# A change to a kernel

A Trainium2 kernel in raw Bass. Each change is traced through the code before it is run; then its result is given, and at the end why.

## The inputs

From the reference program:

~~~python
kernel_name = 'mk_decoder_preln_d1_seqx_r4_a886c4'
~~~

The reference program's inputs, by name, type and shape:

~~~text
x: float32 [4, 1024, 256]
ctx_1024: float32 [4, 77, 256]
L0_attn_WQ: float32 [256, 256]
L0_attn_WK: float32 [256, 256]
L0_attn_WO: float32 [256, 256]
L0_attn_Winv: float32 [256, 256]
L0_attn_U_b: float32 [256, 64]
L0_attn_V_b: float32 [256, 64]
L0_attn_W_b: float32 [256, 64]
L0_attn_bias_b: float32 [256]
L0_attn_U_t: float32 [256, 64]
L0_attn_V_t: float32 [256, 64]
L0_attn_W_t: float32 [256, 64]
L0_attn_X_t: float32 [256, 64]
L0_attn_bias_t: float32 [256]
L0_attn_alpha_bi: float32 []
L0_attn_alpha_tri: float32 []
L0_xattn_q_w: float32 [256, 256]
L0_xattn_k_w: float32 [256, 256]
L0_xattn_norm_w: float32 [256]
L0_xattn_gate_w: float32 [256, 256]
L0_xattn_gate_b: float32 [256]
L0_ffn_w_gate: float32 [704, 256]
L0_ffn_w_up: float32 [704, 256]
L0_ffn_w_down: float32 [256, 704]
~~~

## The kernel

This version passes the check below. Parts that the changes do not touch are left out, as marked.

~~~python
from contextlib import ExitStack
import concourse.bass as bass
from concourse import mybir
F32 = mybir.dt.float32
F32R = mybir.dt.float32r
BF16 = mybir.dt.bfloat16
I32 = mybir.dt.int32
ALU = mybir.AluOpType
ACT = mybir.ActivationFunctionType
AX = mybir.AxisListType
P = 128
LN_EPS = 1e-5
# ... lines 13 to 21 left out
def decoder_layer(nc, x, ctx_in, WQ, WK, WO, Winv, U_b, V_b, W_b, bias_b, U_t, V_t, W_t, X_t, bias_t,
                  alpha_bi, alpha_tri, q_w, k_w, norm_w, gate_w, gate_b, w_gate, w_up, w_down, out):
    B, S, D = x.shape
    C = ctx_in.shape[1]
    R = U_b.shape[1]
    I = w_gate.shape[0]
    KD = D // P
    TPB = S // P
    NT = B * TPB
# ... lines 31 to 37 left out
    CTX0 = P - C
    PAD = C % 2
    OWN = PAD + C
    SCALE = float(D) ** -0.5
    assert D == 2 * P and HTOK == 512 and R == 64 and CH <= 512 and C <= P and CH % QBLOCK == 0
# ... lines 43 to 48 left out
    with ExitStack() as ctx:
# ... lines 50 to 70 left out
        ctx_rows = sb("ctx_rows", [C, B, D])
        out_w1 = sb("out_w1", [P, D])
        out_w2 = sb("out_w2", [R + 1, D])
        ctx_keys = sb("ctx_keys", [P, KD, B * C])
# ... lines 75 to 91 left out
        keys_h, keys_l = (sb(n, [P, KD, OWN + S], F32R) for n in ("keys_h", "keys_l"))
# ... lines 93 to 112 left out
        RPB = RAW // B
# ... lines 114 to 118 left out
        assert RAW <= 9 * KD * D and RPB % QBLOCK == 0 and RAW % B == 0
# ... lines 120 to 136 left out
        vwb, ub2, inner, ut, vt, wt, xt, ut2, ctxT = rooms(prob_flat, 2 * R, 2 * R, 2 * R, R, R, R, R, R + 1, B * C)
        def over(t, *shape):
# ... lines 139 to 143 left out
            elif len(t.shape) == 4:
# ... lines 145 to 158 left out
        ps = ctx.enter_context(nc.psum_tensor("ps", [P, 8, 512], F32))
# ... lines 160 to 167 left out
        s_st1, s_mv1, s_rs1, s_xn, s_t1, s_xnT = (sem(n) for n in ("st1", "mv1", "rs1", "xn_ready", "t1", "xnT_ready"))
# ... lines 169 to 187 left out
        s_xnTl, s_nTl, s_tTl, s_ck, s_ckl = (sem(n) for n in ("xnT_low", "nT_low", "keys_low", "ctx_keys_high", "ctx_keys_low"))
# ... lines 189 to 196 left out
        def _(sp):
# ... lines 198 to 215 left out
            for b in range(1, B):
# ... lines 217 to 223 left out
            with sp.Fori(0, NT) as n:
# ... lines 225 to 228 left out
        def _(pool):
            g = nc.gpsimd
            steps = [0]
            g.sem_inc(s_v, START)
            def after(ins):
                ins.then_inc(s_pc, 1)
                steps[0] += 1
                pool.wait_ge(s_pc, steps[0])
            after(g.memset(ident[:], 0.0))
            after(g.affine_select(out=ident[:], in_=ident[:], compare_op=ALU.not_equal, fill=1.0, base=0,
                                  pattern=[[-1, P]], channel_multiplier=1))
            after(g.tensor_copy(ident16[:], ident[:]))
            after(g.memset(causal[:], 0.0))
            after(g.affine_select(out=causal[:], in_=causal[:], compare_op=ALU.is_ge, fill=MASKED, base=0,
                                  pattern=[[-1, P]], channel_multiplier=1))
            for k, value in enumerate((LN_EPS, RMS_EPS, -0.5, 0.5, -1.0)):
                after(g.memset(powers[:, k, :], value))
            after(g.memset(ones[:], 1.0))
            after(g.iota(tok[:], pattern=[[P, TPB]], base=1, channel_multiplier=1))
            after(g.iota(pos, pattern=[[1, S]], base=1, channel_multiplier=0))
            pool.wait_ge(s_pc, steps[0])
            g.sem_inc(s_const, 1)
# ... lines 251 to 256 stand in the diff
                g.tensor_tensor(shift1[:, c], mv[:, c, 0], powers[:, 4, 0:HALF], ALU.mult).then_inc(s_sh, 1)
                pool.wait_ge(s_sh, q + 1)
                g.tensor_tensor(shift1[:, c], shift1[:, c], rstd1[:, c], ALU.mult).then_inc(s_rs1, 1)
            def factors_half(b, h):
                q = b * 2 + h
                c = slice(h * HALF, (h + 1) * HALF)
                pool.wait_ge(s_mv2, q + 1)
                var = mv2[:, c, 1]
                seq = [
                    (sm[:, 0, c], var, powers[:, 0, 0:HALF], ALU.add),
                    (sm[:, 1, c], sm[:, 0, c], powers[:, 2, 0:HALF], ALU.pow),
                    (sm[:, 2, c], sm[:, 1, c], sm[:, 1, c], ALU.mult),
                    (sm[:, 3, c], sm[:, 2, c], var, ALU.mult),
                    (sm[:, 4, c], sm[:, 3, c], powers[:, 1, 0:HALF], ALU.add),
                    (sm[:, 5, c], sm[:, 4, c], powers[:, 2, 0:HALF], ALU.pow),
                    (sm[:, 6, c], sm[:, 4, c], powers[:, 3, 0:HALF], ALU.pow),
                    (sm[:, 7, c], sm[:, 1, c], sm[:, 5, c], ALU.mult),
                    (sm[:, 8, c], mv2[:, c, 0], powers[:, 4, 0:HALF], ALU.mult),
                    (sm[:, 9, c], sm[:, 8, c], sm[:, 1, c], ALU.mult),
                ]
                for k, (o, a, w, op) in enumerate(seq):
# ... lines 278 to 293 left out
            def wait_apart(col, sem_, value):
                pool.wait_ge(sem_, value)
                g.tensor_tensor(pool_carrier[:, col:col + 1], powers[:, 0, 0:1], powers[:, 1, 0:1], ALU.add)
            def raw_part(b):
                part = raw[:, bass.ds(b * RPB, RPB)] if not isinstance(b, int) else raw[:, b * RPB:(b + 1) * RPB]
                return part, part.rearrange("p (b k) -> p b k", k=QBLOCK)
            def raw_scaled(b):
                part, blk = raw_part(b)
                wait_apart(0, s_wsc, b + 1)
                g.tensor_tensor(blk, blk, wsc[:, 3, :].unsqueeze(2).broadcast_to([P, RBLK, QBLOCK]),
                                ALU.mult).then_inc(s_wy, 1)
            def raw_rounded(b):
                part, blk = raw_part(b)
                wait_apart(1, s_wm, b + 1)
                g.tensor_tensor(part, part, wm[:], ALU.add).then_inc(s_ws, 1)
                wait_apart(2, s_ws, b * 2 + 1)
                g.tensor_tensor(part, part, wm[:], ALU.subtract).then_inc(s_ws, 1)
                wait_apart(3, s_ws, b * 2 + 2)
                g.tensor_tensor(blk, blk, wsc[:, 1, :].unsqueeze(2).broadcast_to([P, RBLK, QBLOCK]),
                                ALU.mult).then_inc(s_wq, 1)
            def rstd3_part(part):
                c = slice(0, NT - TPB) if part == 0 else slice(NT - TPB, NT)
                pool.wait_ge(s_mv3, c.stop)
# ... lines 317 to 328 stand in the diff
                    rstd3_part(0)
                raw_scaled(b)
                if more:
                    factors_half(b + 1, 0)
# ... lines 333 to 347 stand in the diff
                g.tensor_tensor(xy, xy, xm, ALU.add).then_inc(s_xa, 1)
                pool.wait_ge(s_xa, m + 1)
                g.tensor_tensor(xy, xy, xm, ALU.subtract).then_inc(s_xr, 1)
                pool.wait_ge(s_xr, m + 1)
                if not (isinstance(m, int) and m == 0):
                    pool.wait_ge(s_t3, m)
                g.tensor_tensor(xq.rearrange("p (b k) -> p b k", k=QBLOCK), xy.rearrange("p (b k) -> p b k", k=QBLOCK),
                                xs[:, 1, :].unsqueeze(2).broadcast_to([P, XB, QBLOCK]), ALU.mult).then_inc(s_xq, 1)
            def round_h(n):
                pool.wait_ge(s_hm, n + 1)
                if not (isinstance(n, int) and n == 0):
                    pool.wait_ge(s_hq, n)
                g.tensor_tensor(ht, hy, hm, ALU.add).then_inc(s_ht, 1)
                pool.wait_ge(s_ht, n + 1)
                g.tensor_tensor(ht, ht, hm, ALU.subtract).then_inc(s_hr, 1)
            for m in range(4):
                round_x(m)
            round_h(0)
            rstd3_part(1)
            with pool.Fori(1, NT - 3) as n:
                round_x(n + 3)
                round_h(n)
# ... lines 370 to 372 left out
        def _(act):
# ... lines 374 to 382 left out
            def nT_pair(b, j):
                act.wait_ge(s_t2, START + b * 4 + (j + 1))
                a.activation(nT_h[:, :, j * 2 * P:(j + 1) * 2 * P],
                             ps[:, T2_BANK[j], :].rearrange("p (k n) -> p k n", k=KD), ACT.Copy).then_inc(s_nT, 1)
            def keys_half(b, h):
                for m in range(KD):
                    act.wait_ge(s_tt, b * 4 + (h * 2 + m + 1))
                    a.activation(keys_h[:, m, OWN + h * HTOK:OWN + (h + 1) * HTOK], ps[:, TT_BANK[h] + m, :],
                                 ACT.Copy).then_inc(s_tT, 1)
            def ctx_keys_batch(b):
                act.wait_ge(s_t2, START + b * 4 + 1)
                carry()
                a.activation(keys_h[:, :, PAD:OWN], ctx_keys[:, :, bass.ds(b * C, C)], ACT.Copy).then_inc(s_ck, 1)
# ... lines 396 to 400 left out
            def xn_half(b, q, h):
                act.wait_ge(s_rs1, q + 1)
# ... lines 403 to 408 left out
                last.then_inc(s_xn, 1)
            def hid_half(b, h):
                q = b * 2 + h
                act.wait_ge(s_fac, q + 1)
                if not (isinstance(b, int) and b == 0):
# ... lines 414 to 430 left out
            def turn_tile(b, i):
                if i >= 2:
                    act.wait_ge(s_pv, START + b * TPB + (i - 1))
                for c, blocks in enumerate(chunks[i]):
# ... lines 435 to 437 left out
                    if m0 == 0:
                        a.activation(probT[0:C, i % 2, 0, :], ps[0:C, bank, 0:P], ACT.Copy)
                        last = a.activation(probT[:, i % 2, 1:m, :], ps[:, bank, P:m * P], ACT.Copy)
                    else:
                        last = a.activation(probT[:, i % 2, m0:m0 + m, :], ps[:, bank, 0:m * P], ACT.Copy)
                    last.then_inc(s_pT, 1)
            def w_high(t):
                act.wait_ge(s_wt, t + 1)
                a.activation((wg_h, wu_h)[t // KD][:, t % KD, :].rearrange("p (c n) -> p c n", c=2),
                             ps[:, 6:8, 0:CH], ACT.Copy).then_inc(s_wT, 1)
            def wd_copy(t):
                act.wait_ge(s_wt, 2 * KD + (t + 1))
                bank = 6 + t % 2
                if 2 * t + 2 < KI:
                    last = a.activation(wdT[:, 2 * t:2 * t + 2, :], ps[:, bank, :], ACT.Copy)
                else:
                    a.activation(wdT[:, KI - 2, :], ps[:, bank, 0:D], ACT.Copy)
                    last = a.activation(wdT[0:ILAST, KI - 1, :], ps[0:ILAST, bank, D:2 * D], ACT.Copy)
                last.then_inc(s_wT, 1)
            def norm3(m, u):
                fixed = isinstance(m, int)
                act.wait_ge(s_neg, 1 if fixed and m < NT - TPB else 2)
                if not (fixed and m < 2):
# ... lines 461 to 467 stand in the diff
                    if 1 <= i <= TPB:
                        turn_tile(b, i - 1)
                    if more and i in (2, 5):
                        xnT_half(b * 2 + (2 + i // 5), i // 5)
                    if i == 0:
                        nT_pair(b, 2)
                        nT_pair(b, 3)
                    for t in GATES[i]:
                        gate_tile(b, t)
                    if i == 1:
                        keys_half(b, 1)
                    if i == 3:
                        hid_half(b, 1)
                    if more:
                        if i in (1, 4):
                            xn_half(b + 1, b * 2 + (2 + i // 4), i // 4)
                        if i == 6:
                            hid_half(b + 1, 0)
                        if i == TPB:
                            nT_pair(b + 1, 0)
                            nT_pair(b + 1, 1)
                            ctx_keys_batch(b + 1)
                            keys_half(b + 1, 0)
                    else:
                        if 3 <= i < 3 + 2 * KD:
                            w_high(i - 3)
                        if i == 7:
                            norm3(0, 0)
                            norm3(1, 1)
                            wd_copy(0)
                            wd_copy(1)
                        if i == 8:
                            wd_copy(2)
            xn_half(0, 0, 0)
            xnT_half(0, 0)
            act.wait_ge(w_in[1], 16 * 5)
            a.activation(proj_h[:, :, 5 * R:6 * R], xt[:], ACT.Copy)
            act.wait_ge(prep_mm, 2)
            for m in range(KD):
                a.activation(proj_h[:, m, 0:5 * R], ps[:, m, 0:5 * R], ACT.Copy)
                last = a.activation(proj_h[:, m, 6 * R:7 * R], ps[:, m, 5 * R:6 * R], ACT.Copy)
            last.then_inc(prep_ev, 1)
            act.wait_ge(prep_mm, 3)
            a.activation(woT, ps[:, 2, :].rearrange("p (j n) -> p j n", j=KD), ACT.Copy).then_inc(prep_ev, 1)
            act.wait_ge(prep_mm, 4)
            a.activation(out_w1[:], ps[:, 2, 0:D], ACT.Copy)
            a.activation(out_w2[:], ps[0:R + 1, 2, D:2 * D], ACT.Copy).then_inc(prep_ev, 1)
            xn_half(0, 1, 1)
            act.wait_ge(prep_mm, 6)
            a.activation(gwT_h, ps[:, 3, :].rearrange("p (j n) -> p j n", j=KD), ACT.Copy).then_inc(prep_ev, 1)
            act.wait_ge(prep_mm, 7)
            for k in range(KD):
# ... lines 520 to 525 stand in the diff
            last.then_inc(prep_ev, 1)
            act.wait_ge(prep_ev, 6)
# ... lines 528 to 539 stand in the diff
                a.activation(xq_h[:, u, :, :], ps[:, 4, 0:KD * P].rearrange("p (k n) -> p k n", k=KD),
                             ACT.Copy).then_inc(s_xqT, 1)
            def down_turn(n):
                act.wait_ge(s_th2, n + 1)
                act.wait_ge(s_dn, START + n)
                a.activation(hqT[:, 0:4, :], ps[:, 5, :].rearrange("p (k n) -> p k n", n=P), ACT.Copy)
                a.activation(hqT[:, 4, :], ps[:, 6, 0:P], ACT.Copy)
                a.activation(hqT[0:ILAST, 5, :], ps[0:ILAST, 6, P:2 * P], ACT.Copy).then_inc(s_hqT, 1)
            def silu(n, c, first=False):
                act.wait_ge(s_gu, n * 2 + (c + 1))
                if not first:
                    act.wait_ge(s_h, n * 2 - (1 - c))
                a.activation(sg[:, c * CH:(c + 1) * CH], ps[:, c, 0:CH], ACT.Silu).then_inc(s_sg, 1)
            def step(n, u, done=2, left=4):
                if left >= 1:
                    x_high(n + 1, 1 - u)
                silu(n, 1, first=(done == 0))
                if left >= 4:
                    norm3(n + 4, u)
                if done >= 2:
                    down_turn(n - 2)
                if left >= 1:
# ... lines 562 to 568 left out
            with act.Fori(0, NT // 2 - 4) as pr:
# ... lines 570 to 576 left out
        def _(pe):
# ... lines 578 to 616 left out
                last.then_inc(prep_mm, 1)
            def make_att_w():
                for m in range(KD):
                    for k in range(KD):
                        last = mm(ps[:, 5, m * D:(m + 1) * D], kw[:, k, m * P:(m + 1) * P], qw[:, k, :],
                                  start=(k == 0), stop=(k == KD - 1))
                last.then_inc(prep_mm, 1)
            def turn_ctx():
                pe.wait_ge(w_in[4], 16)
                pe.wait_ge(prep_v, 5)
                for k in range(KD):
                    for b in range(B):
                        last = turn(ps[:, 4 + k, b * C:(b + 1) * C], ctx_rows[:, b, k * P:(k + 1) * P], ident[0:C, 0:C])
                last.then_inc(prep_mm, 1)
            def make_ctx_keys():
                pe.wait_ge(prep_ev, 5)
                for m in range(KD):
                    for k in range(KD):
                        last = mm(ps[:, 4 + m, 0:B * C], att_wT[:, k, m * P:(m + 1) * P], ctxT[:, k, :],
                                  start=(k == 0), stop=(k == KD - 1))
                last.then_inc(prep_mm, 1)
            def t1_half(b, q, h):
                pe.wait_ge(s_xn, q + 1)
                if h:
                    pe.wait_ge(s_x1, b * TPB + HALF)
                elif not isinstance(q, int):
                    pe.wait_ge(s_tTl, q * 2)
                for j in range(2):
                    for k in range(KD):
                        for t in range(2):
                            last = turn(ps[:, 6 + j, (k * 2 + t) * P:(k * 2 + t + 1) * P],
                                        xn[:, j * 2 + t, k * P:(k + 1) * P], ident[:])
                    last.then_inc(s_t1, 1)
            def proj_tiles(q, ts):
                for t in ts:
                    if t == 0:
                        pe.wait_ge(s_xnTl, q * 2 + 2)
                    if t >= 2:
                        pe.wait_ge(s_used, q * 4 + (t - 1))
                    m = R if t == 3 else P
                    for k in range(KD):
                        c = slice(t * P, t * P + m)
                        last = mm_parts(ps[0:m, 6 + t % 2, :], (proj_h[:, k, c], proj_l[:, k, c]),
                                        (xnT_h[:, k, :], xnT_l[:, k, :]), start=(k == 0), stop=(k == KD - 1))
                    last.then_inc(s_proj, 1)
            def y_half(b, h):
                pe.wait_ge(s_tri, b * 2 + (h + 1))
                if h == 0:
                    pe.wait_ge(s_used, b * 8 + 4)
                else:
                    pe.wait_ge(s_used, b * 8 + 8)
# ... lines 668 to 698 left out
            def logits_tile(b, i):
                if i == 0:
                    pe.wait_ge(s_tTl, b * 4 + 2)
                    pe.wait_ge(s_ckl, b + 1)
# ... lines 703 to 710 left out
                for lo in [v for v in (CTX0 - PAD, 512, 1024) if v < L]:
                    hi = min(L, (lo // 512 + 1) * 512)
                    diag = hi == L
                    t = slice(lo - CTX0 + PAD, hi - CTX0 + PAD)
                    for k in range(KD):
                        last = mm_parts(flat[:, lo:hi], (nT_h[:, k, q], nT_l[:, k, q]), (keys_h[:, k, t], keys_l[:, k, t]),
# ... lines 717 to 721 left out
            def turn_tile(b, i):
                pe.wait_ge(s_exp, START + b * TPB + (i + 1))
                for c, blocks in enumerate(chunks[i]):
# ... lines 725 to 727 left out
                    for s_, m in enumerate(blocks):
                        if m == 0:
                            last = turn(ps[0:C, 3 + k % 2, 0:P], prob[:, i % 2, CTX0:P], ident[:])
# ... lines 731 to 733 left out
            def pv_tile(b, i):
# ... lines 735 to 740 left out
                mm(ps[:, 5, 0:D], probT[0:C, i % 2, 0, :], crow, start=True, stop=False)
# ... lines 742 to 744 left out
            def turn_w(t):
                src, k = (wg_r, wu_r)[t // KD], t % KD
                pe.wait_ge(s_wq, 2 if t < KD else 3)
                if t == 0:
                    pe.wait_ge(s_tTl, B * 4)
# ... lines 750 to 757 left out
                                    ident[CH - lo:rows_, CH - lo:rows_])
                    else:
                        bank, off = (6, lo) if hi <= CH else (7, lo - CH)
                        last = turn(ps[:, bank, off:off + rows_], src[0:rows_, r, k * P:(k + 1) * P],
                                    ident[0:rows_, 0:rows_])
                last.then_inc(s_wt, 1)
            def turn_wd(t):
                pe.wait_ge(s_wq, B)
                pe.wait_ge(s_wlo, 2 * KD)
                if t == 2:
                    pe.wait_ge(s_wT, 2 * KD + 1)
                for v in range(2):
                    kt = 2 * t + v
                    cols = P if kt < KI - 1 else ILAST
                    for r in range(KD):
                        last = turn(ps[0:cols, 6 + t % 2, v * D + r * P:v * D + (r + 1) * P],
                                    wd_r[:, r, kt * P:kt * P + cols], ident[:])
                last.then_inc(s_wt, 1)
            def x_turn(m, first=False):
                pe.wait_ge(s_xq, m + 1)
                if not first:
                    pe.wait_ge(s_lo, m)
# ... lines 780 to 786 stand in the diff
                    if more and i == 5:
                        y_half(b + 1, 0)
                    if 1 <= i <= TPB:
                        turn_tile(b, i - 1)
                    if more:
                        if i == 4:
                            proj_tiles(b * 2 + 2, (2, 3))
                        if i == 7:
                            proj_tiles(b * 2 + 3, (2, 3))
                        if i == TPB:
                            y_half(b + 1, 1)
                            t2_pair(b + 1, 0)
                            t2_pair(b + 1, 1)
                    if i == 0:
                        t2_pair(b, 2)
                        t2_pair(b, 3)
                    for t in GATES[i]:
                        gate_tile(b, t)
                    if i == 1:
                        tt_half(b, 1)
                    if more and i == 6:
                        proj_tiles(b * 2 + 3, (0, 1))
                    if not more and i == TPB + 1:
                        pe.wait_ge(s_pT, START + B * CPB)
# ... lines 811 to 813 left out
                    if more:
                        if i == 2:
                            t1_half(b + 1, b * 2 + 2, 0)
                        if i == 3:
                            proj_tiles(b * 2 + 2, (0, 1))
# ... lines 819 to 824 left out
                            turn_w(i - 3)
                        if i == 7:
                            turn_wd(0)
                            turn_wd(1)
                        if i == 8:
                            turn_wd(2)
            make_inner()
            pe.wait_ge(s_const, 1)
            t1_half(0, 0, 0)
            make_proj_w()
            pe.wait_ge(w_in[2], 16 * 7)
            turn_weight(2, wo)
            pe.wait_ge(prep_v, 2)
            proj_tiles(0, (0, 1))
            make_out_w()
            proj_tiles(0, (2,))
            pe.wait_ge(w_in[3], 16 * 6)
            make_att_w()
            proj_tiles(0, (3,))
            turn_weight(3, gw)
            pe.wait_ge(prep_ev, 3)
            y_half(0, 0)
# ... lines 847 to 864 stand in the diff
                if not first:
                    pe.wait_ge(s_h, n * 2 - (1 - c))
                cols = slice(c * CH, (c + 1) * CH)
                for bank, wh, wl in ((c, wg_h, wg_l), (2 + c, wu_h, wu_l)):
                    for k in range(KD):
                        mm(ps[:, bank, 0:CH], xq_h[:, u, k, :], wh[:, k, cols], start=(k == 0), stop=False)
                        mm(ps[:, bank, 0:CH], xq_h[:, u, k, :], wl[:, k, cols], start=False, stop=False)
                        last = mm(ps[:, bank, 0:CH], xq_l[:, u, k, :], wh[:, k, cols], start=False,
                                  stop=(k == KD - 1))
                last.then_inc(s_gu, 1)
            def h_turn(n, first=False):
                pe.wait_ge(s_hq, n + 1)
                if not first:
                    pe.wait_ge(s_hqT, START + n)
                for k in range(KI):
                    cols = P if k < KI - 1 else ILAST
                    last = turn(ps[0:cols, 5 + k // 4, (k % 4) * P:(k % 4 + 1) * P], hq[:, k * P:k * P + cols], ident[:])
                last.then_inc(s_th2, 1)
            def down(n):
                pe.wait_ge(s_hqT, START + n + 1)
                pe.wait_ge(s_y3, START + n)
                for k in range(KI):
# ... lines 887 to 901 left out
            gate_up(0, 0, 0, first=True)
            for n in range(4):
                if n == 2:
                    pe.wait_ge(s_wT, 2 * KD + 3)
                step(n, n % 2, done=n)
            with pe.Fori(0, NT // 2 - 4) as pr:
                step(pr * 2 + 4, 0)
                step(pr * 2 + 5, 1)
            for n in range(NT - 4, NT):
                step(n, n % 2, last=(n == NT - 1))
            for n in range(NT - 2, NT):
                h_turn(n)
                down(n)
        @block.vector
        def _(ve):
            v = nc.vector
            for s_ in (s_d, s_y3):
                v.sem_inc(s_, START)
            carried = [0]
            def wait_apart(sem_, value):
                ve.wait_ge(sem_, value)
                v.memset(carrier[:, carried[0]:carried[0] + 1], 0.0)
# ... lines 924 to 929 stand in the diff
                last.then_inc(s_st1, 1)
                wait_apart(s_st1, q + 1)
                for i in range(c0, c0 + HALF):
                    last = v.bn_aggr(mv[:, i, :], st[:, i, :])
                last.then_inc(s_mv1, 1)
            def low(o, whole, high):
                return v.tensor_tensor(o, whole, high.bitcast(F32), ALU.subtract)
            def xnT_low(q):
                for j in range(2):
                    c = slice(j * 2 * P, (j + 1) * 2 * P)
                    ve.wait_ge(s_xnT, q * 2 + (j + 1))
                    low(xnT_l[:, :, c], ps[:, 6 + j, :].rearrange("p (k n) -> p k n", k=KD),
                        xnT_h[:, :, c]).then_inc(s_xnTl, 1)
            def nT_low(b, pairs):
                for j in pairs:
                    c = slice(j * 2 * P, (j + 1) * 2 * P)
                    ve.wait_ge(s_nT, b * 4 + (j + 1))
                    low(nT_l[:, :, c], ps[:, T2_BANK[j], :].rearrange("p (k n) -> p k n", k=KD),
                        nT_h[:, :, c]).then_inc(s_nTl, 1)
            def keys_low(b, h):
                c = slice(OWN + h * HTOK, OWN + (h + 1) * HTOK)
                for m in range(KD):
                    ve.wait_ge(s_tT, b * 4 + (h * 2 + m + 1))
                    low(keys_l[:, m, c], ps[:, TT_BANK[h] + m, :], keys_h[:, m, c]).then_inc(s_tTl, 1)
            def ctx_keys_low(b):
                ve.wait_ge(s_ck, b + 1)
                part = ctx_keys[:, :, 0:C] if isinstance(b, int) else ctx_keys[:, :, bass.ds(b * C, C)]
                low(keys_l[:, :, PAD:OWN], part, keys_h[:, :, PAD:OWN]).then_inc(s_ckl, 1)
            def scan(q, h, o, bank, k):
                ve.wait_ge(s_proj, q * 4 + k)
                start = o[:, HTOK - 1:HTOK] if h else 0.0
                v.tensor_tensor_scan(o[:, :], ones[:].broadcast_to([P, HTOK]), ps[:, bank, :], start, ALU.mult,
                                     ALU.add).then_inc(s_used, 1)
            def bi_half(b, q, h):
                scan(q, h, scanA, 6, 1)
                ve.wait_ge(s_proj, q * 4 + 2)
                ve.wait_ge(s_used, q * 4 + 1)
                ve.wait_ge(s_y, b * TPB)
                v.tensor_tensor(bi[:, h * HTOK:(h + 1) * HTOK], scanA[:], ps[:, 7, :], ALU.mult).then_inc(s_used, 1)
            def tri_half(q, h):
                c = slice(h * HTOK, (h + 1) * HTOK)
                scan(q, h, scanDE, 6, 3)
                ve.wait_ge(s_proj, q * 4 + 4)
                ve.wait_ge(s_used, q * 4 + 3)
                v.tensor_tensor(zE[:], scanDE[R:2 * R, :], inv_row[R:2 * R, c], ALU.mult).then_inc(s_z, 1)
                v.tensor_tensor(tri0, scanDE[0:R, :], ps[0:R, 7, :], ALU.mult).then_inc(s_used, 1)
                ve.wait_ge(s_used, q * 4 + 4)
                ve.wait_ge(s_z, q + 1)
                v.tensor_tensor(tri[0:R, c], tri0, zE[:], ALU.mult).then_inc(s_tri, 1)
            def x1_half(b, h):
                q = b * 2 + h
                for i in range(h * HALF, (h + 1) * HALF):
# ... lines 982 to 994 left out
            def norm2_half(b, h):
                q = b * 2 + h
                ve.wait_ge(s_fac, q + 1)
                if not (isinstance(b, int) and b == 0):
# ... lines 999 to 1037 left out
            def raw_scales(b):
                part = raw[:, bass.ds(b * RPB, RPB)] if not isinstance(b, int) else raw[:, b * RPB:(b + 1) * RPB]
                ve.wait_ge(w_in[5], 16 * 5)
                v.tensor_reduce(wsc[:, 0, :], part.rearrange("p (b k) -> p b k", k=QBLOCK), AX.X, ALU.max,
# ... lines 1042 to 1048 left out
            def raw_rounder(b):
                part = raw[:, bass.ds(b * RPB, RPB)] if not isinstance(b, int) else raw[:, b * RPB:(b + 1) * RPB]
                ve.wait_ge(s_wy, b + 1)
                v.tensor_scalar(wm[:].bitcast(I32), part.bitcast(I32), EXPONENT_BITS, None,
# ... lines 1053 to 1060 left out
            def shift3(part):
                c = slice(0, NT - TPB) if part == 0 else slice(NT - TPB, NT)
                ve.wait_ge(s_r3, 2 * part + 2)
# ... lines 1064 to 1071 left out
            def x_scales(m):
                ve.wait_ge(s_xc, m * XSTEPS + 1)
                if not (isinstance(m, int) and m == 0):
                    ve.wait_ge(s_xq, m)
                v.tensor_scalar(xs[:, 1, :], xs[:, 0, :], 1.0 / FP4_TOP, SCALE_FLOOR, ALU.mult, ALU.max)
                v.tensor_scalar(xs[:, 2, :], xs[:, 0, :], TIE_DOWN / FP4_TOP, SCALE_FLOOR, ALU.mult, ALU.max).then_inc(s_xc, 1)
            def x_inverse(m):
                ve.wait_ge(s_xc, m * XSTEPS + 2)
                v.reciprocal(xs[:, 3, :], xs[:, 2, :]).then_inc(s_xc, 1)
            def x_scaled(m, u):
                ve.wait_ge(s_xc, m * XSTEPS + 3)
                v.tensor_tensor(blk(xy), blk(xh[u]), wide(xs[:, 3, :], XB), ALU.mult).then_inc(s_xy, 1)
            def x_exponent(m):
                ve.wait_ge(s_xy, m + 1)
                v.tensor_scalar(xm.bitcast(I32), xy.bitcast(I32), EXPONENT_BITS, None, ALU.bitwise_and).then_inc(s_xc, 1)
            def x_rounder(m):
                ve.wait_ge(s_xc, m * XSTEPS + 4)
                v.tensor_scalar(xm, xm, 1.0, ROUNDER, ALU.max, ALU.mult).then_inc(s_xm, 1)
            def x_low(m, u):
                ve.wait_ge(s_xqT, m + 1)
                v.tensor_tensor(xq_l[:, u, :, :], ps[:, 4, 0:KD * P].rearrange("p (k n) -> p k n", k=KD),
                                xq_h[:, u, :, :].bitcast(F32), ALU.subtract).then_inc(s_lo, 1)
            def x_chain(m):
                x_max(m, m % 2)
                x_scales(m)
                x_inverse(m)
# ... lines 1098 to 1104 stand in the diff
                    if more:
                        if i == 4:
                            tri_half(b * 2 + 2, 0)
                        if i == 5:
                            x1_half(b + 1, 0)
                        if i == 7:
                            tri_half(b * 2 + 3, 1)
                        if i == TPB:
                            x1_half(b + 1, 1)
                            nT_low(b + 1, (0, 1))
                            ctx_keys_low(b + 1)
                        if i == TPB + 1:
                            norm2_half(b + 1, 1)
                            max_tile(b + 1, 0)
                    for t in GATES[i]:
                        gate_tile(b, t)
                    if i == 0:
                        nT_low(b, (2, 3))
# ... lines 1123 to 1132 stand in the diff
                        raw_scales(b)
                    if not more and i == TPB + 1:
                        x_low(0, 0)
                    if i >= 2:
                        mix_tile(b, i - 2)
                    if i == 5:
                        raw_rounder(b)
                    if more:
                        if i == 2:
                            xnT_low(b * 2 + 2)
                        if i == 3:
                            bi_half(b + 1, b * 2 + 2, 0)
                        if i == 5:
                            xnT_low(b * 2 + 3)
                        if i == 6:
                            norm2_half(b + 1, 0)
                        if i == TPB:
                            keys_low(b + 1, 0)
                    else:
                        if 3 <= i < 3 + 2 * KD:
                            w_low(i - 3)
                        if i == 6:
                            shift3(0)
                        if i in (7, 8):
                            x_chain(i - 7)
            norm1_half(0, 0, 0)
            ve.wait_ge(prep_mm, 1)
            v.tensor_copy(inner[:], ps[:, 0, 0:2 * P].rearrange("p (j n) -> p j n", j=KD)).then_inc(prep_v, 1)
            norm1_half(0, 1, 1)
            ve.wait_ge(s_const, 1)
            v.reciprocal(inv_count[:], tok[:])
            xnT_low(0)
            ve.wait_ge(prep_ev, 1)
            for m in range(KD):
                low(proj_l[:, m, 0:5 * R], ps[:, m, 0:5 * R], proj_h[:, m, 0:5 * R])
                low(proj_l[:, m, 6 * R:7 * R], ps[:, m, 5 * R:6 * R], proj_h[:, m, 6 * R:7 * R])
            low(proj_l[:, :, 5 * R:6 * R], xt[:], proj_h[:, :, 5 * R:6 * R]).then_inc(prep_v, 1)
            ve.wait_ge(w_in[2], 16 * 7)
            v.tensor_scalar(ub2[:, :, R:2 * R], ub2[:, :, 0:R], alphas[:, 0:1], None, ALU.mult)
# ... lines 1172 to 1176 left out
            v.tensor_copy(tri[R:R + 1, :], pos[R:R + 1, :]).then_inc(prep_v, 1)
            ve.wait_ge(prep_v, 4)
            bi_half(0, 0, 0)
            tri_half(0, 0)
            ve.wait_ge(prep_mm, 5)
            ve.wait_ge(w_in[3], 16 * 6)
            for m in range(KD):
                last = v.tensor_tensor(att_wT[:, m, :], ps[:, 5, m * D:(m + 1) * D], norm_row[:], ALU.mult)
            last.then_inc(prep_v, 1)
            ve.wait_ge(prep_v, 5)
            for m in range(KD):
                last = v.tensor_scalar(att_w[:, m, :], att_wT[:, m, :], norm_col[:, m:m + 1], None, ALU.mult)
            last.then_inc(s_fillc, 1)
            ve.wait_ge(s_fillc, 2)
            v.tensor_copy(att_h, att_w).then_inc(s_fillc, 1)
            ve.wait_ge(s_fillc, 3)
            low(att_l, att_w, att_h).then_inc(prep_v, 1)
            x1_half(0, 0)
            xnT_low(1)
            norm2_half(0, 0)
            bi_half(0, 1, 1)
            v.reciprocal(inv_row[R:2 * R, HTOK:S], pos[R:2 * R, HTOK:S]).then_inc(prep_v, 1)
# ... lines 1199 to 1204 stand in the diff
            ctx_keys_low(0)
            if PAD:
                low(keys_l[:, :, 0:PAD], ctx_keys[:, :, 0:PAD], keys_h[:, :, 0:PAD])
            keys_low(0, 0)
            norm2_half(0, 1)
            ve.wait_ge(prep_mm, 8)
# ... lines 1211 to 1218 stand in the diff
                v.tensor_tensor(hh[:, c * CH:(c + 1) * CH], sg[:, c * CH:(c + 1) * CH], ps[:, 2 + c, 0:CH],
                                ALU.mult).then_inc(s_h, 1)
            def h_max(n):
                ve.wait_ge(s_h, n * 2 + 2)
                v.tensor_reduce(hs[:, 0, :], blk(hh), AX.X, ALU.max, apply_absolute_value=True).then_inc(s_hc, 1)
            def h_scales(n, row):
                ve.wait_ge(s_hc, n * HSTEPS + 1)
                v.tensor_scalar(hs[:, row, :], hs[:, 0, :], 1.0 / FP4_TOP, SCALE_FLOOR, ALU.mult, ALU.max)
                v.tensor_scalar(hs[:, 2, :], hs[:, 0, :], TIE_DOWN / FP4_TOP, SCALE_FLOOR, ALU.mult, ALU.max).then_inc(s_hc, 1)
            def h_inverse(n):
                ve.wait_ge(s_hc, n * HSTEPS + 2)
                v.reciprocal(hs[:, 3, :], hs[:, 2, :]).then_inc(s_hc, 1)
            def h_scaled(n, first):
                ve.wait_ge(s_hc, n * HSTEPS + 3)
                if not first:
                    ve.wait_ge(s_ht, n)
                v.tensor_tensor(blk(hy), blk(hh), wide(hs[:, 3, :], HB), ALU.mult).then_inc(s_hy, 1)
            def h_exponent(n, first):
                ve.wait_ge(s_hy, n + 1)
                if not first:
                    ve.wait_ge(s_hr, n)
# ... lines 1240 to 1283 left out
            with ve.Fori(0, NT // 2 - 4) as pr:
# ... lines 1285 to 1313 left out
~~~

## The check

Each version is built for the chip and then run in the instruction-level simulator with its race detector on. The run must end, and the outputs must be finite and agree with the reference within bounds. A version can fail by a data race, a semaphore race, a deadlock, NaN or inf, wrong values, a read of memory that it has not written, or a refusal by the build. The simulator fills memory that was never written with NaN and refuses most reads of bytes that still belong to an earlier tile.

## Change 1, to the kernel above

~~~diff
--- before.py
+++ after.py
@@ -251,6 +251,8 @@
             def rstd_half(q, h):
                 c = slice(h * HALF, (h + 1) * HALF)
                 pool.wait_ge(s_mv1, q + 1)
+                if not isinstance(q, int) or q >= 2:
+                    pool.wait_ge(s_xn, q - 1)
                 g.tensor_tensor(rstd1[:, c], mv[:, c, 1], powers[:, 0, 0:HALF], ALU.add).then_inc(s_ve1, 1)
                 pool.wait_ge(s_ve1, q + 1)
                 g.tensor_tensor(rstd1[:, c], rstd1[:, c], powers[:, 2, 0:HALF], ALU.pow)
@@ -317,12 +319,8 @@
                 g.tensor_tensor(rstd3[:, 0, c], mv3[:, c, 1], powers[:, 0, c], ALU.add).then_inc(s_r3, 1)
                 pool.wait_ge(s_r3, 2 * part + 1)
                 g.tensor_tensor(rstd3[:, 0, c], rstd3[:, 0, c], powers[:, 2, c], ALU.pow).then_inc(s_r3, 1)
-            def batch(b, more):
-                if more:
-                    rstd_half(b * 2 + 2, 0)
+            def batch(b, more, ahead=False):
                 base_half(b, 0)
-                if more:
-                    rstd_half(b * 2 + 3, 1)
                 values_half(b, 1)
                 base_half(b, 1)
                 if not more:
@@ -333,15 +331,21 @@
                 raw_rounded(b)
                 if more:
                     factors_half(b + 1, 1)
+                    if ahead:
+                        rstd_half(b * 2 + 4, 0)
+                        rstd_half(b * 2 + 5, 1)
                     values_half(b + 1, 0)
             rstd_half(0, 0)
             rstd_half(1, 1)
             factors_half(0, 0)
             factors_half(0, 1)
+            rstd_half(2, 0)
+            rstd_half(3, 1)
             pool.wait_ge(w_in[3], 16 * 6)
             values_half(0, 0)
-            with pool.Fori(0, B - 1) as b:
-                batch(b, True)
+            with pool.Fori(0, B - 2) as b:
+                batch(b, True, ahead=True)
+            batch(B - 2, True)
             batch(B - 1, False)
             def round_x(m):
                 pool.wait_ge(s_xm, m + 1)
@@ -461,7 +465,7 @@
                     act.wait_ge(s_xy, m - 1)
                 at = (lambda k: rstd3[:, k, m:m + 1]) if fixed else (lambda k: rstd3[:, k, bass.ds(m, 1)])
                 a.activation(xh[u], X[:, m, :], ACT.Identity, bias=at(1), scale=at(0)).then_inc(s_xh, 1)
-            def batch(b, more):
+            def batch(b, more, ahead=False):
                 for i in range(TPB + 2):
                     if i < TPB:
                         exp_tile(b, i)
@@ -520,6 +524,8 @@
                 last = a.activation(ctxT[:, k, :], ps[:, 4 + k, 0:B * C], ACT.Copy)
             last.then_inc(prep_ev, 1)
             xnT_half(1, 1)
+            nT_pair(0, 0)
+            nT_pair(0, 1)
             act.wait_ge(prep_mm, 8)
             for m in range(KD):
                 last = a.activation(ctx_keys[:, m, :], ps[:, 4 + m, 0:B * C], ACT.Copy)
@@ -528,12 +534,11 @@
             if PAD:
                 a.activation(keys_h[:, :, 0:PAD], ctx_keys[:, :, 0:PAD], ACT.Copy)
             a.activation(keys_h[:, :, PAD:OWN], ctx_keys[:, :, 0:C], ACT.Copy).then_inc(s_ck, 1)
-            nT_pair(0, 0)
-            nT_pair(0, 1)
             hid_half(0, 0)
             keys_half(0, 0)
-            with act.Fori(0, B - 1) as b:
-                batch(b, True)
+            with act.Fori(0, B - 2) as b:
+                batch(b, True, ahead=True)
+            batch(B - 2, True)
             batch(B - 1, False)
             def x_high(m, u):
                 act.wait_ge(s_t3, m + 1)
@@ -780,7 +785,7 @@
                 for k in range(KD):
                     last = turn(ps[:, 4, k * P:(k + 1) * P], xq[:, k * P:(k + 1) * P], ident[:])
                 last.then_inc(s_t3, 1)
-            def batch(b, more):
+            def batch(b, more, ahead=False):
                 for i in range(TPB + 2):
                     if i < TPB:
                         logits_tile(b, i)
@@ -847,18 +852,18 @@
             turn_ctx()
             t1_half(0, 1, 1)
             proj_tiles(1, (0, 1))
-            make_ctx_keys()
-            proj_tiles(1, (2,))
             t2_pair(0, 0)
             t2_pair(0, 1)
-            proj_tiles(1, (3,))
+            proj_tiles(1, (2, 3))
+            make_ctx_keys()
             y_half(0, 1)
             pe.wait_ge(prep_v, 6)
             tt_half(0, 0)
             pe.wait_ge(prep_v, 8)
             pe.wait_ge(prep_ev, 6)
-            with pe.Fori(0, B - 1) as b:
-                batch(b, True)
+            with pe.Fori(0, B - 2) as b:
+                batch(b, True, ahead=True)
+            batch(B - 2, True)
             batch(B - 1, False)
             def gate_up(n, u, c, first=False):
                 pe.wait_ge(s_lo, n + 1)
@@ -924,6 +929,8 @@
                 carried[0] += 1
             def norm1_half(b, q, h):
                 wait_apart(x_in[h], b * 16 + 16)
+                if not isinstance(b, int) or b:
+                    wait_apart(s_rs1, q - 1)
                 c0 = h * HALF
                 for i in range(c0, c0 + HALF):
                     last = v.bn_stats(st[:, i, :], X[:, b * TPB + i, :])
@@ -1098,7 +1105,7 @@
                 x_scaled(m, m % 2)
                 x_exponent(m)
                 x_rounder(m)
-            def batch(b, more):
+            def batch(b, more, ahead=False):
                 for i in range(TPB + 2):
                     if 1 <= i < TPB:
                         max_tile(b, i)
@@ -1123,10 +1130,8 @@
                     if i == 1:
                         keys_low(b, 1)
                     if more:
-                        if i == 0:
-                            norm1_half(b + 1, b * 2 + 2, 0)
-                        if i == 2:
-                            norm1_half(b + 1, b * 2 + 3, 1)
+                        if i in (5, 7) and ahead:
+                            norm1_half(b + 2, b * 2 + (4 + i // 7), i // 7)
                         if i == 6:
                             bi_half(b + 1, b * 2 + 3, 1)
                     if i == 4:
@@ -1199,6 +1204,8 @@
             ve.wait_ge(prep_v, 7)
             tri_half(1, 1)
             nT_low(0, (0, 1))
+            norm1_half(1, 2, 0)
+            norm1_half(1, 3, 1)
             x1_half(0, 1)
             ve.wait_ge(prep_ev, 4)
             low(gwT_l, ps[:, 3, :].rearrange("p (j n) -> p j n", j=KD), gwT_h).then_inc(prep_v, 1)
@@ -1211,8 +1218,9 @@
             v.memset(wg_r[:, KI - 1, :], 0.0)
             v.memset(wu_r[:, KI - 1, :], 0.0).then_inc(s_pad, 1)
             max_tile(0, 0)
-            with ve.Fori(0, B - 1) as b:
-                batch(b, True)
+            with ve.Fori(0, B - 2) as b:
+                batch(b, True, ahead=True)
+            batch(B - 2, True)
             batch(B - 1, False)
             def h_chunk(n, c):
                 ve.wait_ge(s_sg, n * 2 + (c + 1))
~~~

### Trace

1. Hunks, in order.
- Pool `rstd_half`: new wait `s_xn >= q-1` for q >= 2 (rstd1, shift1).
- Pool `batch`: the two leading `rstd_half` calls go. With `ahead`, halves 2b+4 and 2b+5 run after `factors_half(b + 1, 1)`.
- Pool prologue: `rstd_half(2, 0)` and `(3, 1)` added. The loop becomes `Fori(0, B - 2)`, then `batch(B - 2, True)` with a Python int, then `batch(B - 1, False)`.
- Act: `batch` signature; `nT_pair(0, 0/1)` move before the wait on `prep_mm` 8; same loop split.
- PE: `batch` signature; `make_ctx_keys` (banks 4, 5) moves behind `t2_pair` and `proj_tiles(1, (2, 3))`; same loop split.
- Vector: `norm1_half` gains `wait_apart(s_rs1, q - 1)`. Calls run two batches ahead at i = 5 and 7, and two go in the prologue; same loop split.

2. Is rstd1/shift1 reuse covered? `rstd_half(2, 0)` overwrites the half that `xn_half(0, 0, 0)` reads; its `last.then_inc(s_xn, 1)` gives 1, and the wait is `s_xn >= 1`. Trip b: half 2b+4 waits 2b+3, which is the count after the xn of half 2b+2, issued by Act at i = 1 of batch b. Half 2b+5 waits 2b+4, from i = 4. The new wait covers the reuse.

3. Is mv reuse covered? Vector writes mv for q after `s_rs1 >= q-1`, which is the completion of Pool's last step of half q-2, reached after its mv reads. For q = 2 it needs 1; for q = 2b+4 it needs 2b+3. Pool has issued 2b+4 halves before batch b. The line `wait_apart(s_rs1, q - 1)` orders it. Each `wait_apart` takes a fresh column of `carrier`. The traced norm1 halves go from four with 2 columns each (8) to 2+2+3+3+3+3 = 16. The allocation of `carrier` is left out, so this stays undecided.

4. Do the prologue waits form a cycle? Pool `rstd_half(2, 0)` needs `s_mv1 >= 3`. Vector supplies it after `nT_low(0, (0, 1))`, but Pool first runs `factors_half(0, 1)`, which waits `s_mv2 >= 2`, apparently the statistics of `x1_half(0, 1)`. Vector's `norm1_half(1, ...)` waits, beside its own `s_st1`, only for `s_rs1` 1 and 2 and the X loads, then runs `x1_half(0, 1)`. No Vector step there needs Pool's third half. SP's load lines are left out.

5. PE now runs `t2_pair(0, 0/1)` before `proj_tiles(1, (2, 3))`. The Vector steps `norm2_half(0, 0)` and `bi_half(0, 1, 1)` precede `tri_half(1, 1)` and do not need those projections. Act's `nT_pair` follows `xnT_half(1, 1)` and precedes the wait on `prep_mm` 8, matching PE's new order. `make_ctx_keys` waits `prep_ev` 5, given by the ctxT copy earlier on Act. No cycle shows. T2_BANK is left out, so the bank overlap of t2 with 4 and 5 is not decided here.

6. In batch b Pool waits at half 2b+5 for `s_mv1 >= 2b+6`, produced by Vector at i = 7. Pool reaches it after `factors_half(b + 1, 1)`, which follows `x1_half(b + 1, 1)` at i = 8. Vector is therefore already past it. The last looped trip, b = B-3, makes halves 2B-2 and 2B-1, and `batch(B - 2, True)` makes none: every half is made exactly once.

7. The split makes b an int where only a loop register stood before, so tests on `isinstance` must be read again. `raw_part` and `raw_scales` slice by b in the int case too. `hid_half` and `norm2_half` test `b == 0` as well. Two printed tests do not.

8. `t1_half(b + 1, b * 2 + 2, 0)` at PE i = 2 has:
`elif not isinstance(q, int): pe.wait_ge(s_tTl, q * 2)`.
For a looped trip, q = 2b+2 and the wait is 4b+4, the count after both `keys_low(b, 1)` subtractions. In `batch(B - 2, True)` q is the int 2B-2, so no wait is emitted. It then turns into `ps[:, 6 + j, ...]`, banks 6 and 7.

9. Does that wait protect those banks? `keys_low(b, 1)` reads `ps[:, TT_BANK[h] + m, :]`, two banks, and increments `s_tTl`. The table is left out, but `turn_w(0)`, whose copies read `ps[:, 6:8, 0:CH]`, likewise has `pe.wait_ge(s_tTl, B * 4)` before its turns. Both waits of the writers of banks 6 and 7 point to half 1's keys lying there.

10. Does another chain order it? The remaining wait of `t1_half` is `s_xn >= q+1`. Act's `xn_half` follows `keys_half(b, 1)` at i = 1, so Act's read is ordered. Its `s_rs1 >= q+1` is met by a half that Pool makes in the batch before, so it brings nothing from the current Vector batch. PE's `turn_tile(b, 1)` waits `s_exp`, which reaches back to `max_tile(b, 1)`; Vector issues that at the top of i = 1, before `keys_low(b, 1)`. So no printed wait covers Vector's PSUM read. PE writes banks that Vector may still be reading; the Trainium skill's PSUM page says that two engines on one bank and quadrant collide and the hardware does not arbitrate. The waits in `gate_tile` and in part of `logits_tile` are left out.

11. The second test is in `ctx_keys_low`:
`part = ctx_keys[:, :, 0:C] if isinstance(b, int) else ctx_keys[:, :, bass.ds(b * C, C)]`.
At i = TPB of `batch(B - 2, True)` it gets B-1 as an int and takes batch 0's columns. Act's `ctx_keys_batch(B - 1)` rounds the columns from (B-1)*C into `keys_h`. Then `keys_l` = keys of batch 0 minus the high part of batch B-1, and high plus low gives batch 0's context keys. The last batch's context logits are wrong but finite on every schedule.

12. Ranking: the lost `s_tTl` wait is met at i = 2 of batch B-2, and the wrong slice only at i = 8, visible when outputs are compared. With the race detector on, the unordered PSUM access should be reported during the run, before that comparison. The forecast is a data race on banks 6 and 7 between PE's `t1_half` and Vector's `keys_low`; wrong values is the alternative if an unseen wait orders them.

Verdict before the run: it fails with a data race (chance of passing: 3 in 100).

### Result

The version failed with a data race.

~~~text
PsumBankConflict: PSUM bank conflict (core 0): PE WRITE(ps) and the earlier DVE READ(ps) both use PSUM bank 6, partitions 0-31, and nothing orders them: the earlier instruction is DVE instruction #522 and engine PE is only synchronized with DVE instructions through #521.
Prior Instruction I-4506 : DVE TensorTensor wait:S[tT_ready]>=11 out=[dt.float32r@keys_l_set+590:[[2204, 128], [1, 512]]] in=[dt.float32@ps_set+3072:[[4096, 128], [1, 512]], dt.float32@keys_h_set+590:[[2204, 128], [1, 512]]] op=AluOpType.subtract  update:S[keys_low]++1
Current Instruction I-2359 :  PE Matmult wait:S[xn_ready]>=7 out=[dt.float32@ps_set+3072:[[4096, 128], [1, 128]]] in=[dt.float32@ident_set:[[128, 128], [1, 128]], dt.float32@xn_sums_set:[[2048, 128], [1, 128]]] start_tensor_calc=True stop_tensor_calc=True is_transpose=True tile_size=(128, 128) tile_position=(0, 0) 
~~~

## Trying a fix

Steps 8 to 10 found it: PE's xn_ready>=7 is `t1_half` with q = 6, DVE's tT_ready>=11 is `keys_low(2, 1)`, m = 0. Bank 6 needs the keys_low wait for 12. Step 11's `ctx_keys_low` slice is the same integer slip and is mended too.

~~~diff
--- before.py
+++ after.py
@@ -645,5 +645,5 @@
                 if h:
                     pe.wait_ge(s_x1, b * TPB + HALF)
-                elif not isinstance(q, int):
+                elif not isinstance(q, int) or q:
                     pe.wait_ge(s_tTl, q * 2)
                 for j in range(2):
@@ -961,5 +961,5 @@
             def ctx_keys_low(b):
                 ve.wait_ge(s_ck, b + 1)
-                part = ctx_keys[:, :, 0:C] if isinstance(b, int) else ctx_keys[:, :, bass.ds(b * C, C)]
+                part = ctx_keys[:, :, b * C:(b + 1) * C] if isinstance(b, int) else ctx_keys[:, :, bass.ds(b * C, C)]
                 low(keys_l[:, :, PAD:OWN], part, keys_h[:, :, PAD:OWN]).then_inc(s_ckl, 1)
             def scan(q, h, o, bank, k):
~~~

For q = 6 the wait is for 12, the count after both subtractions of `keys_low(2, 1)`, which Vector issues at i = 1 without needing this turn, so no cycle appears. For q = 0 no wait is emitted, as before. The integer slice now follows b, and b = 0 is unchanged. The remaining risk is a similar integer test in left-out lines of `xn_half`, `x1_half`, `t2_pair` or `values_half`, which would show only after this fault. Chance of passing: 77 in 100.

The patched version passed the check.

The run confirms the two hunks together, in the simulator; the patched version was not run on a chip, and neither hunk was tested alone. The patch cures the fault and restores only the order and the slice that the loop had. "Bank 6 needs the keys_low wait for 12" is too strong: the m = 0 subtraction brings `s_tTl` to 11, and 12 also covers m = 1. The wait could also stand before the `t1_half` call at i == 2.

## Why change 1 failed

The deciding rule is on the Trainium skill's PSUM page: the hardware does not arbitrate, a TensorE write that meets a VectorE read on one bank and quadrant raises `PSUM_COLLISION`, and readers mostly get wrong data. Before the change this batch was a looped trip, and its register q made `t1_half` emit the wait of `s_tTl`. A chip whose timing overlaps the two accesses is harmed; not run.

The trace in hindsight. Steps 8 to 10 decided it and hold. Step 9 inferred banks 6 and 7 with TT_BANK left out; the message confirms bank 6. Step 10 left waits in `gate_tile` and `logits_tile` open; the message shows none ordered this pair. On the doubts on `carrier` (step 3) and T2_BANK (step 5): the patched version keeps those edits and passes, as far as the simulator checks. Step 11 also holds by the code: for b = 3 the integer branch takes batch 0's columns. The patched version mends it, but its effect alone was not run.

To carry over. When a loop's last trip is peeled into a call with a Python int, reread each `isinstance(…, int)` test that stood for "first trip": check that every wait and slice it guards still comes out as it did for the loop register.
